# Moving more attention probability blocks to DMA transposes, with a third staging buffer and a rewritten selection of chunks

A Trainium2 kernel in raw Bass, reviewed for correctness before it was run.

## The reference

~~~python
import numpy as np
import jax
import jax.numpy as jnp
def _softmax(x, axis=-1):
    return jax.nn.softmax(x, axis=axis)
def _gelu(x):
    return jax.nn.gelu(x, approximate=True)
def _silu(x):
    return jax.nn.silu(x)
def _sigmoid(x):
    return jax.nn.sigmoid(x)
def _layernorm(x, axis=-1, eps=1e-05):
    m = jnp.mean(x, axis=axis, keepdims=True)
    v = jnp.var(x, axis=axis, keepdims=True)
    return (x - m) / jnp.sqrt(v + eps)
def _scatter_add(tgt, idx, src, axis=0):
    return tgt.at[idx].add(src)
def _segment_sum(src, seg, n):
    return jax.ops.segment_sum(src, seg, n)
kernel_name = 'mk_recurrent_d1_jaxref_r4_7fabcd'
def setup_inputs(seed: int=0):
    np.random.seed(seed)
    _w = jnp.asarray
    def _L0_attn_setup():
        import jax, jax.numpy as jnp
        import numpy as np
        B, S, D = (4, 512, 256)
        SCALE = 1.0 / np.sqrt(D)
        key = jax.random.key(seed)
        k1, k2, k3 = jax.random.split(key, 3)
        x = jax.random.normal(k1, (B, S, D), dtype=jnp.float32)
        bound = 1.0 / np.sqrt(D)
        W_qk = jax.random.uniform(k2, (D, D), minval=-bound, maxval=bound, dtype=jnp.float32)
        W_v = jax.random.uniform(k3, (D, D), minval=-bound, maxval=bound, dtype=jnp.float32)
        alibi_slope = jnp.full((1,), 0.5, dtype=jnp.float32)
        return {'x': x, 'W_qk': W_qk, 'W_v': W_v, 'alibi_slope': alibi_slope}
    _L0_attn_in = _L0_attn_setup()
    def _L0_ffn_setup():
        import math
        import jax, jax.numpy as jnp
        import numpy as np
        B, S, D, F, E = (8, 512, 256, 1024, 8)
        CAPACITY_FACTOR = 1.0
        key = jax.random.key(seed)
        k1, k2, k3, k4 = jax.random.split(key, 4)
        x = jax.random.normal(k1, (B, S, D), dtype=jnp.float32)
        Wr = jax.random.normal(k2, (D, E), dtype=jnp.float32) * (1.0 / math.sqrt(D))
        W1 = jax.random.normal(k3, (E, D, F), dtype=jnp.float32) * (1.0 / math.sqrt(D))
        W2 = jax.random.normal(k4, (E, F, D), dtype=jnp.float32) * (1.0 / math.sqrt(F))
        return {'x': x, 'Wr': Wr, 'W1': W1, 'W2': W2}
    _L0_ffn_in = _L0_ffn_setup()
    _d = {'L0_attn_x': _L0_attn_in['x'], 'L0_attn_W_qk': _L0_attn_in['W_qk'], 'L0_attn_W_v': _L0_attn_in['W_v'], 'L0_attn_alibi_slope': _L0_attn_in['alibi_slope'], 'L0_ffn_Wr': _L0_ffn_in['Wr'], 'L0_ffn_W1': _L0_ffn_in['W1'], 'L0_ffn_W2': _L0_ffn_in['W2']}
    _x0 = _d['L0_attn_x']
    _d['L0_attn_x'] = jax.random.normal(jax.random.fold_in(jax.random.key(seed), 1), (2, 2048, 256), dtype=_x0.dtype)
    del _x0
    return _d
def reference(L0_attn_x, L0_attn_W_qk, L0_attn_W_v, L0_attn_alibi_slope, L0_ffn_Wr, L0_ffn_W1, L0_ffn_W2):
    def _L0_attn_ref(x, W_qk, W_v, alibi_slope):
        import jax, jax.numpy as jnp
        import numpy as np
        B, S, D = (4, 512, 256)
        SCALE = 1.0 / np.sqrt(D)
        seq_len = x.shape[1]
        scores = jnp.einsum('bqe,bke->bqk', x @ W_qk, x) * SCALE
        kpos = jnp.arange(seq_len, dtype=x.dtype)[None, :]
        qpos = jnp.arange(seq_len, dtype=x.dtype)[:, None]
        scores = scores + (kpos - qpos) * alibi_slope[0]
        causal = qpos >= kpos
        scores = jnp.where(causal, scores, -jnp.inf)
        attn = jax.nn.softmax(scores, axis=-1)
        v = x @ W_v.T
        return jnp.einsum('bqk,bkd->bqd', attn, v)
    def _L0_ffn_ref(x, Wr, W1, W2):
        import math
        import jax, jax.numpy as jnp
        import numpy as np
        B, S, D, F, E = (8, 512, 256, 1024, 8)
        CAPACITY_FACTOR = 1.0
        b, s, d = x.shape
        t = b * s
        cap = max(math.ceil(t * CAPACITY_FACTOR / E), 1)
        xf = x.reshape(t, d)
        probs = jax.nn.softmax(xf.astype(jnp.float32) @ Wr, axis=-1)
        eidx = jnp.argmax(probs, axis=-1)
        p_tok = jnp.take_along_axis(probs, eidx[:, None], axis=1)[:, 0]
        onehot = jax.nn.one_hot(eidx, E, dtype=jnp.int32)
        rank_all = jnp.cumsum(onehot, axis=0) - onehot
        rank = jnp.take_along_axis(rank_all, eidx[:, None], axis=1)[:, 0]
        keep = rank < cap
        slot = jnp.where(keep, rank, cap)
        dispatch = jnp.zeros((E, cap + 1), dtype=jnp.int32).at[eidx, slot].set(jnp.arange(t, dtype=jnp.int32))
        valid = jnp.zeros((E, cap + 1), dtype=bool).at[eidx, slot].set(keep)
        dispatch = dispatch[:, :cap]
        valid = valid[:, :cap]
        xe = xf[dispatch]
        h = jnp.maximum(jnp.einsum('ecd,edf->ecf', xe, W1), 0.0)
        ye = jnp.einsum('ecf,efd->ecd', h, W2)
        pe = p_tok[dispatch]
        ye = ye * (pe * valid.astype(ye.dtype))[:, :, None]
        y = jnp.zeros((t, d), dtype=x.dtype).at[dispatch.reshape(-1)].add(ye.reshape(E * cap, d).astype(x.dtype))
        return y.reshape(b, s, d)
    x = L0_attn_x
    xn = _layernorm(x, axis=-1)
    s = _L0_attn_ref(xn, L0_attn_W_qk, L0_attn_W_v, L0_attn_alibi_slope)
    g = _silu(_L0_ffn_ref(xn, L0_ffn_Wr, L0_ffn_W1, L0_ffn_W2))
    x = x + s * g
    return x
_drawn_inputs = setup_inputs
def setup_inputs(seed=0):
    import zlib
    import numpy as np
    out = dict(_drawn_inputs(seed))
    spreads = {}
    factors = {'L0_attn_W_qk': 3.262}
    for name, (base, spread) in spreads.items():
        noise = np.random.default_rng([zlib.crc32(name.encode()), seed]).standard_normal(out[name].shape)
        drawn = base * np.exp(spread * noise) if base else spread * noise
        out[name] = jnp.asarray(drawn.astype(out[name].dtype))
    for name, factor in factors.items():
        out[name] = (out[name] * factor).astype(out[name].dtype)
    return out
~~~

## The kernel before

This version passed the check below.

Parts that the change does not touch are left out, as marked.

~~~python
from contextlib import ExitStack
import concourse.bass as bass
from concourse import mybir
P = 128
B, S, D = 2, 2048, 256
E, F = 8, 1024
T = B * S
CAP = T // E
KD = D // P
NT = S // P
TILES = B * NT
GT = 4
GTOK = GT * P
NG = NT // GT
GROUPS = B * NG
NF = F // P
SJ = CAP // P
ROW = D + 8
PCOL, TCOL = 0, 1
NOWHERE = float(1 << 20)
PIECE = 512
WCOLS = KD * F
PIECES = WCOLS // PIECE
X_UP = 2.0 ** 2
ACC_DOWN = 2.0 ** -8 / X_UP
W_TOP = 14
E_TOP = 4
UNDO = 2.0 ** 8
SM_SCALE = 2.0 ** -4
P_UP = 2.0 ** 14
VCOLS = D + 2
EPS = 1e-5
HALVED = 6
PICK, SPLIT, QRY, VAL = -2, -1, 0, KD
RANK = HALVED
UNITS = HALVED + 1
LATE = GROUPS - 1
REST = TILES - GT
HB = 4
NX = 3
LEAD = 2
SPLIT_AT = {1: (0, 1), 2: (2,), 3: (3,), 4: (4,), 5: (5,), 6: (6, 7)}
MAX_AT = {2: (0, 1), 3: (2, 3), 4: (4, 5), 5: (6, 7)}
# ... lines 44 to 47 left out
ALU = mybir.AluOpType
ACT = mybir.ActivationFunctionType
AX = mybir.AxisListType
def chunks(t):
    return t % NT // GT + 1 if 0 <= t < TILES else 0
def chunk_no(t, c):
    return sum(chunks(k) for k in range(t)) + c
def chunk_blocks(t, c):
    return GT if c < chunks(t) - 1 else t % GT + 1
def key_slot(b, g):
    return g if g else b * NG
def coming(t):
    return chunks(t + 1) if t + 1 != REST else 0
def left(t):
    return chunks(t - 1) if t != REST else 0
def layer_kernel(nc, x, w_qk, w_v, slope, w_r, w_e, out, slots, rows, tops, gates):
    with ExitStack() as ctx:
        def sb(name, shape, dt=F32):
            return ctx.enter_context(nc.sbuf_tensor(name, shape, dt))
        def sem(name):
            return ctx.enter_context(nc.semaphore(name))
        ident = sb("ident", [P, P])
        before = sb("before", [P, P], F16)
        ones = sb("ones", [P, P], F16)
        ranks = sb("ranks", [P, GT, E])
        bias = sb("bias", [P, S])
        slope_c = sb("slope_c", [P, 1])
        wqk_h = sb("wqk_h", [P, KD, D], F16)
        wqk_l = sb("wqk_l", [P, KD, D], F16)
        wvr_h = sb("wvr_h", [P, KD, D + E], F16)
        wvr_l = sb("wvr_l", [P, KD, D + E], F16)
        small_max = sb("small_max", [P, 3])
        small_row = sb("small_row", [3, 1])
# ... lines 81 to 94 left out
        xnr += [backs.rearrange("p j d -> p (j d)")[:, 0:GT * ROW].rearrange("p (j r) -> p j r", j=GT)]
        halves = [xnr[k][:, :, 0:D].bitcast(F16) for k in range(NX)]
        xn_h = [halves[k][:, :, 0:D] for k in range(NX)]
        xn_l = [halves[k][:, :, D:2 * D] for k in range(NX)]
# ... lines 99 to 107 left out
        rstd = [sb(f"rstd{k}", [P, GT]) for k in range(2)]
        xT = sb("xT", [P, NG + 1, GT, 2 * KD, P], F16)
        v_h = sb("v_h", [P, NG + 1, GT, VCOLS], F16)
        even = sb("even", [P, 4 * KD])
        v_l = sb("v_l", [P, NG + 1, GT, D], F16)
        qT_h = [sb(f"qT_h{k}", [P, KD, GTOK], F16) for k in range(2)]
        qT_l = [sb(f"qT_l{k}", [P, KD, GTOK], F16) for k in range(2)]
        logits = sb("logits", [P, 2, GT, E])
        lmax = sb("lmax", [P, GT])
# ... lines 117 to 120 left out
        kmax = sb("kmax", [P, GT])
        chosen = sb("chosen", [P, GT, E], F16)
        counts = sb("counts", [P, GT + 1, E])
        place = sb("place", [P, GT, E])
# ... lines 125 to 139 left out
        rinv = sb("rinv", [P, 2])
        pT = sb("pT", [P, 2, NT, 2, P], F16)
        wsmall = sc[:, 1, 0:3 * KD * D].rearrange("p (a k n) -> p a k n", a=3, k=KD)
        raw = sb("raw", [P, 2, WCOLS])
        wraw = [sc, raw]
        w_h = [sb(f"w_h{k}", [P, 2, WCOLS], F16) for k in range(2)]
        w_l = [sb(f"w_l{k}", [P, 2, WCOLS], F16) for k in range(2)]
        pmax = sb("pmax", [P, 2, PIECES])
        wmax = sb("wmax", [P, 2])
        wtop = sb("wtop", [P, 2])
        wrow = sb("wrow", [2, 1])
        wrep = sb("wrep", [2, P])
        wexp = sb("wexp", [P, 2])
        wup = [sb(f"wup{k}", [P, 2]) for k in range(2)]
        wdn = sb("wdn", [P, 2])
        ymul = [sb(f"ymul{k}", [P, 1]) for k in range(2)]
        xeT = [sb(f"xeT{k}", [P, 2 * KD, CAP], F16) for k in range(2)]
        enote = [sb(f"enote{k}", [P, SJ, ROW - D]) for k in range(2)]
        pk = [sb(f"pk{k}", [P, SJ]) for k in range(2)]
        get_idx = [sb(f"get_idx{k}", [P, SJ], U32) for k in range(2)]
        put_idx = [sb(f"put_idx{k}", [P, SJ], U32) for k in range(2)]
        hid_h = sb("hid_h", [P, HB, CAP], F16)
        hid_l = sb("hid_l", [P, HB, CAP], F16)
        gate = sb("gate", [P, SJ, D])
        wall = gate.rearrange("p j d -> p (j d)")[:, 0:2 * P]
        back = [[backs[:, j, :] for j in range(SJ)],
                [xg[j // 2].rearrange("p g d -> p (g d)")[:, j % 2 * 2 * D:(j % 2 + 1) * 2 * D] for j in range(SJ)]]
        p_rows = [sb(f"p_rows{k}", [P, GT, 2, P], F16) for k in range(2)]
        warm = sb("warm", [P, 5])
        root = sb("root", [P, GT])
        seed = [sb(f"seed{k}", [P, GT]) for k in range(2)]
        seed_sq = sb("seed_sq", [P, GT])
        seed_sqv = sb("seed_sqv", [P, GT])
        bank = [ctx.enter_context(nc.psum_tensor(f"bank{k}", [P, 512], F32)) for k in range(8)]
        sc_ps, tr_ps, pv_ps, aux = bank[0:2], bank[2:4], bank[4:6], bank[6:8]
        small_turn, small_back = bank[1][0:3, 0:P], bank[6][:, 0:3]
        x_ps = pv_ps
        w_turn, w_back = aux[0][0:2, 0:P], aux[1][:, 0:2]
        y_ps = [[bank[2 + 2 * k + j // 2][:, j % 2 * D:(j % 2 + 1) * D] for j in range(SJ)] for k in range(2)]
        x_in = [sem(f"x_in{k}") for k in range(2)]
        small_in = sem("small_in")
        slope_in = sem("slope_in")
        slots_empty = sem("slots_empty")
        out_first = [sem(f"out_first{k}") for k in range(2)]
        rows_x = [sem(f"rows_x{k}") for k in range(2)]
        rows_s = [sem(f"rows_s{k}") for k in range(2)]
# ... lines 186 to 223 left out
        xn_lo = sem("xn_lo")
        aux_full = sem("aux_full")
        aux_read = sem("aux_read")
        hi_made = sem("hi_made")
        logits_made = sem("logits_made")
        bias_rest = sem("bias_rest")
        below_made = sem("below_made")
        lexp_made = sem("lexp_made")
        chosen_made = sem("chosen_made")
        prob_set = sem("prob_set")
        slot_made = sem("slot_made")
        score_full = sem("score_full")
        score_read = sem("score_read")
        least_made = sem("least_made")
        exp_made = sem("exp_made")
        turned = sem("turned")
        pT_hi = sem("pT_hi")
        pT_lo = sem("pT_lo")
        pT_in = [sem(f"pT_in{k}") for k in range(2)]
        pv_full = sem("pv_full")
        s_made = sem("s_made")
        w_maxed = sem("w_maxed")
        w_put = sem("w_put")
        w_spread = sem("w_spread")
        w_turned = sem("w_turned")
        w_repeated = sem("w_repeated")
        w_told = sem("w_told")
        w_scaled = sem("w_scaled")
        w_hi = sem("w_hi")
        w_lo = sem("w_lo")
        idx_made = sem("idx_made")
        h_full = sem("h_full")
        h_hi = sem("h_hi")
        h_lo = sem("h_lo")
        y_full = sem("y_full")
        gate_made = sem("gate_made")
        gated = sem("gated")
# ... lines 261 to 267 left out
        x_g = x.rearrange("(g j p) d -> g p j d", p=P, j=GT)
        out_g = out.rearrange("(g j p) d -> g p j d", p=P, j=GT)
        rows_g = rows.rearrange("(g j p) d -> g p j d", p=P, j=GT)
        gates_e = gates.rearrange("(e j p) d -> e p j d", p=P, j=SJ)
        last_s, last_g, last_in = so[LATE % 2], so[1 - LATE % 2], xn
        slots_e = slots.rearrange("(e j p) d -> e p j d", p=P, j=SJ)
        slots_r = slots[:, 0:D].bitcast(F16).rearrange("(e r) d -> e r d", r=CAP)
        w_k = w_e.rearrange("e k p n -> e p k n")
        block = ctx.enter_context(nc.Block())
        def score_bank(t, n):
            return aux[n % 2] if t == REST else sc_ps[n % 2]
        def least(t):
            return cmin[:, t % 2, 0:1] if chunks(t) == 1 else rmin[:, t % 2:t % 2 + 1]
        def steps(t):
            return range(max(coming(t), chunks(t), left(t)))
        def last_step(t, c):
            return c == len(steps(t)) - 1
        def by_dma(t, c):
            if t in (REST - 1, TILES - 1):
                return False
            if chunks(t) == 4:
                return c == 1 if t == NT - 1 else c in ((1, 2) if t < NT else (0, 1, 2))
            return chunks(t) == 3 and c < 2
        def turn_no(t, c):
            return sum(not by_dma(k, m) for k in range(t) for m in range(chunks(k))) + sum(not by_dma(t, m) for m in range(c))
        def dma_no(t, c):
            return chunk_no(t, c) - turn_no(t, c)
        def chunk_cols(t, c):
            return slice(c * GTOK, c * GTOK + chunk_blocks(t, c) * P)
        def turned_halves(t, c):
            at = pT[:, t % 2, c * GT:c * GT + chunk_blocks(t, c), :, :]
            return at[:, :, 0, :], at[:, :, 1, :]
        def row_halves(t, c):
            k = dma_no(t, c) % 2
            return p_rows[k][:, :, 0, :], p_rows[k][:, :, 1, :]
        def in_blocks(ap):
            return ap.rearrange("p (b t) -> p b t", t=P)
        def units_after(t, c):
            g, j = t // GT + 1, t % GT
            first, last = c == 0, last_step(t, c)
            early = {0: [(1, QRY), (1, QRY + 1)], 1: [(1, VAL), (1, VAL + 1), (0, PICK)],
                     2: [(1, VAL + 2), (1, VAL + 3)], 3: [(0, RANK)] * first, 4: [(1, PICK)] * last,
                     5: [(1, RANK)] * last, 6: [(2, QRY), (2, QRY + 1)] * first + [(2, VAL), (2, VAL + 1)] * last,
                     7: [(2, VAL + 2), (2, VAL + 3)] * last, 8: [(2, PICK)] * first + [(2, RANK)] * (c == 1),
                     NT + GT: [(NG + 1, RANK)] * first}.get(t, [])
            if g >= LATE or t < 2 * GT:
                mine = []
            elif j == 0:
                mine = [QRY, QRY + 1] * last
            elif j < GT - 1:
                mine = [VAL + 2 * j - 2, VAL + 2 * j - 1] * last
            else:
                mine = [PICK] * first + [RANK] * (last and g != NG + 1)
            later = [(n, SPLIT) for n in SPLIT_TILE if (t, c) == (SPLIT_TILE[n], 1 if chunks(t) == GT else len(steps(t)) - 1)]
            end = {REST - 8: [SPLIT] * first,
                   REST - 5: [VAL, VAL + 1] * last,
                   REST - 4: [VAL + 2, VAL + 3] * first + [PICK] * (c == 1),
                   REST - 3: [RANK] * first,
                   REST - 2: [QRY, QRY + 1] * last}.get(t, [])
            return early + [(g, n) for n in mine] + later + [(LATE, n) for n in end]
        SPLIT_TILE = {2: 3, 3: 6, 4: 10, 5: 13, 6: 15}
        STATS_TILE = {4: 3, 8: 4, 11: 5, 13: 6, 14: 7}
        FIRST_MAX, FIRST_SCALE, FIRST_SPLIT = (9, 9, 9, 9, 10, 10, 10, 11), 12, (13, 13, 13, 14, 15, 20, 21, 22)
        SECOND_MAX = (25, 25, 26, 26, 26, 27, 27, 27)
        SECOND_LOAD = 23
        FIRST_ROWS = REST - 2
        in_order = [(0, n) for n in range(RANK)]
        in_order += [(g, n) for t in range(REST) for c in steps(t) for g, n in units_after(t, c) if n >= QRY]
        in_halves = [(g, n) for g, n in in_order if n < RANK]
        def unit_no(g, n):
            return in_order.index((g, n))
        def half_no(g, n):
            return in_halves.index((g, n))
        def part(n, t, c):
            tight = len(steps(t)) - (3 if coming(t) > chunks(t) else 2)
            free = [s for s in steps(t) if s != tight]
            calm = [s for s in free if PICK not in [m for _, m in units_after(t, s)]] or free
            return [k for k in range(n) if calm[k * len(calm) // n] == c]
        def ahead_of_low(t, c):
            return 0 < c == chunks(t) < coming(t)
        def share(tiles, t, c):
            at = [q for q in range(2 * PIECES) if tiles[q] == t]
# ... lines 350 to 367 left out
        def _(sp):
# ... lines 369 to 377 left out
            def turn(g):
                at = key_slot(g // NG, g % NG)
                if g > NG:
                    sp.wait_ge(score_full, chunk_no(NT, 0))
                for j in range(GT):
                    sp.wait_ge(xn_lo, rows_to(g))
# ... lines 384 to 397 left out
                sp.wait_ge(out_first[k], n)
                sp.wait_ge(rows_x[k], n)
                sp.dma_start(xg[k][:, :, :], x_g[g + 2]).then_inc(x_in[k], 16)
            def group_s(g):
                sp.wait_ge(s_made, g * GT + GT)
                sp.dma_start(rows_g[g][:, :, D:2 * D], so[g % 2][:, :, :]).then_inc(rows_s[g % 2], 16)
            def next_rows(e):
                k = e % 2
                if e >= 2:
                    sp.wait_ge(h_full, (e - 1) * NF)
                    sp.wait_ge(idx_made, e - 1)
                sp.dma_start(enote[k][:, :, :], slots_e[e][:, :, D:ROW]).then_inc(enote_in[k], 16)
                sp.dma_start_transpose(xeT[k][:, :, :], slots_r[e]).then_inc(xeT_in[k], 16)
            def chunk_turn(t, c):
                i = dma_no(t, c)
                sp.wait_ge(pT_lo, chunk_no(t, c) + 1)
                sp.wait_ge(pv_full, t - 1)
                sp.dma_start_transpose(pT[:, t % 2, c * GT:c * GT + GT, :, :].rearrange("p b h t -> p (b h) t"),
                                       p_rows[i % 2][:, :, :, :].rearrange("p b h t -> p (b h t)")
                                       ).then_inc(pT_in[i % 2], 16)
            def next_weights(e):
                k = e % 2
                sp.wait_ge(w_lo, (e - 1) * 2 * PIECES)
                sp.dma_start(wraw[k][:, :, :], w_k[e]).then_inc(w_in[k], 16)
            sp.wait_ge(small_in, 48)
            group_out(0)
            group_in(0)
            rows_of(0)
            for t in range(REST):
                g = t // GT
                if t % GT == 0 and g + 1 < LATE and g + 1 != NG + 1:
                    group_out(g + 1)
                if t % GT == 1:
                    if g + 1 <= NG:
                        group_in(g + 1)
                    if g:
                        group_s(g - 1)
                if t == 1:
                    rows_of(1)
                if t == 5:
                    sp.dma_start(raw[:, :, :], w_k[0]).then_inc(w_in[1], 16)
                if t == SPLIT_TILE[NG + 1]:
                    group_out(NG + 1)
                for c in steps(t):
                    if by_dma(t, c):
                        chunk_turn(t, c)
                if t == SPLIT_TILE[NG + 1]:
                    group_in(NG + 1)
                for n in (*SPLIT_TILE, LATE):
                    if t == {5: 14, LATE: REST - 8}.get(n, SPLIT_TILE.get(n)):
                        turn(n)
                if t == FIRST_SCALE - 1:
                    spread(0)
                if t == SECOND_LOAD:
                    sp.wait_ge(w_lo, 2 * PIECES)
                    sp.dma_start(raw[:, :, :], w_k[1]).then_inc(w_in[1], 16)
                if t == FIRST_ROWS:
                    for k in range(NX):
                        sp.wait_ge(slots_out[k], len(range(k, GROUPS, NX)) * GT * 16)
                    next_rows(0)
                    next_rows(1)
            spread(1)
            sp.wait_ge(turned, turn_no(REST, 0))
            sp.wait_ge(pT_lo, chunk_no(REST, 0))
            sp.dma_start(sc[:, :, :], w_k[2]).then_inc(w_in[0], 16)
            group_s(LATE - 1)
            def gates_out(e):
                sp.wait_ge(gate_made, (e + 1) * SJ + 2 * SJ)
                sp.dma_start(gates_e[e], gate[:, :, :]).then_inc(gates_put, 16)
            for e in range(E):
# ... lines 468 to 471 left out
                if e == E - 2:
                    sp.wait_ge(xn_lo, rows_to(LATE))
                    sp.dma_start(last_in[:, :, :], x_g[LATE]).then_inc(last_x, 16)
                gates_out(e)
            for t in range(REST, TILES):
                for c in steps(t):
                    if by_dma(t, c):
                        chunk_turn(t, c)
            for j in range(GT):
                if j < 2:
                    sp.wait_ge(mixed_pool, j + 1)
                else:
                    sp.wait_ge(mixed_dve, j - 1)
                sp.dma_start(out_g[LATE][:, j, :], last_s[:, j, :]).then_inc(out_last, 16)
            sp.wait_ge(out_last, GT * 16)
        @block.gpsimd
# ... lines 488 to 662 left out
        def _(dve):
# ... lines 664 to 914 left out
            def tile(t):
                for c in steps(t):
# ... lines 917 to 920 left out
                    for g, n in units_after(t, c):
                        if n == RANK:
                            unit(g, n)
                    if (t, c) == (SPLIT_TILE[2] + 1, 0):
                        split(2)
                    if c < chunks(t):
                        low(t, c)
                    if last_step(t, c) and left(t):
                        finish(t - 1)
                    for g, n in units_after(t, c):
                        if n != RANK and (g, n) != (2, SPLIT):
                            unit(g, n)
                    between(t, c)
# ... lines 934 to 953 left out
            def expert(e):
                k, o, more, far = e % 2, 1 - e % 2, e + 1 < E, e + 2 < E
                for f in range(NF):
                    if more or f + LEAD < NF:
                        hidden(e * NF + f + LEAD, f + LEAD)
                    if not more and f < 2:
                        score(REST, 2 * f)
                        score(REST, 2 * f + 1)
                    if f == 2:
                        take_rows(e)
                    if more:
                        if f == 0 and e:
                            repeat_top(e + 1)
                        if f == min(SPLIT_AT):
                            scale(e + 1, o)
                        for q in SPLIT_AT.get(f, ()):
                            split_low(wraw[o], e + 1, o, q)
                    if far:
                        if f == min(MAX_AT):
                            dve.wait_ge(w_in[k], e // 2 * 16 + (48 if k else 16))
                        for q in MAX_AT.get(f, ()):
                            largest(wraw[k], q)
            for e in range(E):
                expert(e)
            for t in range(REST, TILES):
                tile(t)
                if t == REST + 2:
                    dve.wait_ge(last_gates, GT * 16)
                    step(v.tensor_scalar(last_g[:, 2:GT, :], last_g[:, 2:GT, :], value_mul[:, 0:1], None, ALU.mult))
            finish(TILES - 1)
        @block.scalar
        def _(act):
            a_ = nc.scalar
            act.dma_start(wsmall[:, 1], w_v.rearrange("(k p) n -> p k n", p=P)).then_inc(small_in, 16)
            act.dma_start(xg[0][:, :, :], x_g[0]).then_inc(x_in[0], 16)
            act.wait_ge(small_in, 48)
            act.dma_start(xg[1][:, :, :], x_g[1]).then_inc(x_in[1], 16)
            act.wait_ge(consts_made, 1)
            def split(g):
                k = g % NX
                if g >= NX:
                    act.wait_ge(slots_out[k], g // NX * GT * 16)
                    if g - NX >= 2:
                        act.wait_ge(xT_in[k], turned_to(g - NX))
                act.wait_ge(xn_made, made_to(g))
                a_.activation(xn_h[k][:, :, :], xn[:, :, :], ACT.Copy, scale=X_UP).then_inc(xn_hi, 1)
            def chance(g):
                act.wait_ge(below_made, g + 1)
                a_.activation(lexp[:, :, :], below[:, :, :], ACT.Exp).then_inc(lexp_made, 1)
            def unit(g, n):
# ... lines 1004 to 1009 left out
                a, at = aux[u % 2], key_slot(g // NG, g % NG)
                act.wait_ge(aux_full, u + 1)
                if n < VAL:
                    a_.activation(qT_h[g % 2][:, n - QRY, :], a[:, :], ACT.Copy, scale=ACC_DOWN).then_inc(hi_made, 1)
                else:
                    if g >= 2 and n == VAL:
                        act.wait_ge(below_made, g - 1)
                    a_.activation(logits[:, g % 2, n - VAL, :], a[:, D:D + E], ACT.Copy, scale=logit_mul[:, 0:1]
                                  ).then_inc(logits_made, 1)
                    a_.activation(v_h[:, at, n - VAL, 0:D], a[:, 0:D], ACT.Copy, scale=ACC_DOWN).then_inc(hi_made, 1)
            def probs(t, cs):
                k = t % 2
                act.wait_ge(least_made, t + 1)
                for c in cs:
                    cols = slice(c * GTOK, c * GTOK + chunk_blocks(t, c) * P)
                    a_.activation(sc[:, k, cols], sc[:, k, cols], ACT.Exp, bias=least(t), scale=-1.0
                                  ).then_inc(exp_made, 1)
            def high(t, c):
                n, w = chunk_no(t, c), chunk_blocks(t, c) * P
                if by_dma(t, c):
                    i = dma_no(t, c)
                    act.wait_ge(exp_made, n + 1)
                    if i >= 2:
                        act.wait_ge(pT_in[i % 2], i // 2 * 16)
                    hi, _ = row_halves(t, c)
                    p = sc[:, t % 2, chunk_cols(t, c)]
                else:
                    act.wait_ge(turned, turn_no(t, c) + 1)
                    hi, _ = turned_halves(t, c)
                    p = tr_ps[n % 2][:, 0:w]
                a_.activation(hi, in_blocks(p), ACT.Copy, scale=P_UP).then_inc(pT_hi, 1)
            def split_high(buf, e, k, q):
                m, cols = piece(q)
                act.wait_ge(w_scaled, e + 1)
                a_.activation(w_h[k][:, m, cols], buf[:, m, cols], ACT.Copy, scale=wup[k][:, m:m + 1]
                              ).then_inc(w_hi, 1)
            def hidden(m, f):
                act.wait_ge(h_full, m + 1)
                a_.activation(hid_h[:, f % HB, :], sc_ps[f % 2][:, :], ACT.Relu).then_inc(h_hi, 1)
            def small_highs():
                a_.activation(wvr_h[:, :, D:D + E], wsmall[:, 2, :, 0:E], ACT.Copy, scale=small_up[:, 2:3]
                              ).then_inc(small_hi, 1)
                for k in range(KD):
                    act.wait_ge(wv_turned, k + 1)
                    a_.activation(wvr_h[:, k, 0:D], tr_ps[k][:, 0:D], ACT.Copy, scale=small_up[:, 1:2]
                                  ).then_inc(small_hi, 1)
            def turned_high(g, h):
                act.wait_ge(x_turned, 2 * g + h + 1)
                hi, _ = tile_rows(g, h)
                a_.activation(hi, turned_tiles(h), ACT.Copy, scale=X_UP).then_inc(xT_hi, 1)
            def roots(g):
                act.wait_ge(var_made, var_to(g))
                a_.activation(root[:, :], var[g][:, :], ACT.Sqrt).then_inc(root_made, 1)
            def mean(j):
                act.wait_ge(x_in[1], 16)
                a_.activation(so[0][:, j, :], xg[1][:, j, :], ACT.Copy, scale=1.0 / D, accum_out=mv[1][:, j, 0:1]
                              ).then_inc(mean_made, 1)
            def square(j):
                act.wait_ge(mean_made, j - 1)
                a_.activation(so[1][:, j, :], xg[1][:, j, :], ACT.Square, bias=mv[1][:, j, 0:1], scale=-1.0,
                              accum_out=mv[1][:, j, 1:2]).then_inc(square_made, 1)
# ... lines 1071 to 1073 left out
            square(2)
            act.wait_ge(small_scaled, 1)
            a_.activation(wqk_h[:, :, :], wsmall[:, 0], ACT.Copy, scale=small_up[:, 0:1]).then_inc(small_hi, 1)
            mean(3)
            turned_high(0, 0)
            turned_high(0, 1)
            square(3)
            act.dma_start(slots.rearrange("(k p) r -> p k r", p=P),
                          empty[:, :].unsqueeze(1).to_broadcast([P, T // P, ROW])).then_inc(slots_empty, 16)
            small_highs()
# ... lines 1084 to 1094 left out
            def tile(t):
                for c in steps(t):
                    if c < chunks(t):
                        high(t, c)
                    if (t, c) == (REST, 1):
                        a_.activation(warm[:, 3:4], empty[:, 0:1], ACT.Exp)
                    ahead = min(coming(t), 2) if last_step(t, c) and (c or t % GT != 1) else 0
                    if ahead:
                        probs(t + 1, range(ahead))
# ... lines 1104 to 1106 left out
                    for q in share(FIRST_SPLIT, t, c):
                        split_high(raw, 0, 0, q)
                    if last_step(t, c) and ahead < coming(t):
                        probs(t + 1, range(ahead, coming(t)))
                    for g, n in units_after(t, c):
                        if n == PICK:
                            chance(g)
            for t in range(REST):
                tile(t)
            act.wait_ge(consts_made, 1)
            a_.activation(warm[:, 0:1], empty[:, 0:1], ACT.Silu)
            for f in range(LEAD):
                hidden(f, f)
            def expert(e):
                k, o, more = e % 2, 1 - e % 2, e + 1 < E
                for f in range(NF):
                    if more or f + LEAD < NF:
                        hidden(e * NF + f + LEAD, f + LEAD)
                    if not more and f == 1:
                        a_.activation(warm[:, 1:2], empty[:, 0:1], ACT.Exp)
                    if not more and f in (2, 3):
                        probs(REST, range(2 * f - 4, 2 * f - 2))
                    if not more and f == 4:
                        a_.activation(warm[:, 2:3], empty[:, 0:1], ACT.Silu)
                    if more:
                        for q in SPLIT_AT.get(f, ()):
                            split_high(wraw[o], e + 1, o, q)
                act.wait_ge(idx_made, e + 1)
                if e:
                    act.wait_ge(gates_put, e * 16)
                for j in range(SJ):
                    act.wait_ge(y_full, e * (SJ // 2) + j // 2 + 1)
                    act.wait_ge(done_made, e * SJ + SJ)
                    a_.activation(gate[:, j, :], y_ps[k][j], ACT.Silu, scale=pk[k][:, j:j + 1]).then_inc(gate_made, 1)
            for e in range(E):
                expert(e)
            for t in range(REST, TILES):
                tile(t)
        @block.tensor
        def _(pe):
# ... lines 1147 to 1150 left out
            def unit(g, n):
# ... lines 1152 to 1155 left out
                if u >= 2:
                    pe.wait_ge(aux_read, u - 1)
                if n == (VAL if g == LATE else QRY):
                    if g < 2:
                        pe.wait_ge(xT_lo, 2 * g + 2 if g else 1)
# ... lines 1161 to 1164 left out
                if n < VAL:
                    cols = slice((n - QRY) * P, (n - QRY + 1) * P)
                    for j in [slice(0, 2), slice(2, GT)] if g == 0 else [slice(0, GT)]:
                        if g == 0 and j.start:
                            pe.wait_ge(xT_lo, 2)
                        for d in range(KD):
# ... lines 1171 to 1191 left out
            def score(t, c):
                n, m, w, g = chunk_no(t, c), chunk_blocks(t, c), chunk_blocks(t, c) * P, t // GT
                at = key_slot(t // NT, c)
                if c == 0 and t % GT == 0:
                    pe.wait_ge(aux_read, unit_no(g, VAL - 1) + 1)
                if n >= 2:
                    pe.wait_ge(score_read, n - 1)
                rows_ = slice(t % GT * P, (t % GT + 1) * P)
                for d in range(KD):
                    last = product(score_bank(t, n)[:, 0:w], qT_h[g % 2][:, d, rows_], qT_l[g % 2][:, d, rows_],
                                   xT[:, at, 0:m, d, :], xT[:, at, 0:m, KD + d, :], d == 0, d == KD - 1)
                last.then_inc(score_full, 1)
            def turn(t, c):
                n = chunk_no(t, c)
                pe.wait_ge(exp_made, n + 1)
                if n >= 2:
                    pe.wait_ge(pT_lo, n - 1)
                for q in range(chunk_blocks(t, c)):
                    col = c * GTOK + q * P
                    last = pe.transpose(tr_ps[n % 2][:, q * P:(q + 1) * P], sc[:, t % 2, col:col + P], ident[:, :])
                last.then_inc(turned, 1)
            def values(t, c):
                n, at = chunk_no(t, c), key_slot(t // NT, c)
                if by_dma(t, c):
                    i = dma_no(t, c)
                    pe.wait_ge(pT_in[i % 2], i // 2 * 16 + 16)
                else:
                    pe.wait_ge(pT_lo, n + 1)
                if c == chunks(t) - 1:
                    pe.wait_ge(aux_read, unit_no(t // GT, VAL + t % GT) + 1)
                if c == 0 and t >= 2:
                    pe.wait_ge(s_made, t - 1)
                for q in range(chunk_blocks(t, c)):
                    kb = c * GT + q
                    p_h, p_l = pT[:, t % 2, kb, 0, :], pT[:, t % 2, kb, 1, :]
                    pe.matmul(pv_ps[t % 2][:, 0:D + 1], p_h, v_h[:, at, q, 0:D + 1],
                              start=kb == 0, stop=False)
                    pe.matmul(pv_ps[t % 2][:, 0:D], p_h, v_l[:, at, q, :], start=False, stop=False)
                    last = pe.matmul(pv_ps[t % 2][:, 0:D + 1], p_l, v_h[:, at, q, 0:D + 1],
                                     start=False, stop=kb == t % NT)
                if c == chunks(t) - 1:
                    last.then_inc(pv_full, 1)
            def up(e, f, k, first=False):
                if f == 0:
# ... lines 1236 to 1244 left out
            def down(e, f, k, tiles=range(SJ)):
# ... lines 1246 to 1250 left out
                for j in tiles:
                    rows_ = slice(j * P, (j + 1) * P)
                    last = product(y_ps[k][j], hid_h[:, f % HB, rows_], hid_l[:, f % HB, rows_],
                                   w_h[k][:, 1, cols], w_l[k][:, 1, cols], f == 0 and j % 2 == 0, f == NF - 1, True)
                    if f == NF - 1 and j % 2:
                        last.then_inc(y_full, 1)
            def warm_up(n):
# ... lines 1258 to 1294 left out
            def tile(t):
                for c in steps(t):
                    if c < coming(t):
                        score(t + 1, c)
                    if c < left(t):
                        values(t - 1, c)
                    if c < chunks(t) and not by_dma(t, c):
                        turn(t, c)
                    for g, n in units_after(t, c):
# ... lines 1304 to 1307 left out
            up(0, 0, 0, True)
            for c in range(chunks(REST - 1)):
                values(REST - 1, c)
            up(0, 1, 0, True)
            pe.wait_ge(s_made, REST)
            def expert(e):
                k, o, more = e % 2, 1 - e % 2, e + 1 < E
                for f in range(NF):
                    if f + LEAD < NF:
                        up(e, f + LEAD, k)
                    elif more:
                        up(e + 1, f + LEAD - NF, o)
                    if not more and f < 2:
                        if f == 0:
                            pe.wait_ge(w_scaled, E)
                        score(REST, 2 * f)
                        score(REST, 2 * f + 1)
                    if more or f < NF - LEAD:
                        down(e, f, k)
                    if more and e and f == 1:
                        pe.wait_ge(w_repeated, e)
                        pe.wait_ge(w_scaled, e + 1)
                        pe.transpose(w_back, wrep[:, :], ident[0:2, 0:2]).then_inc(w_told, 1)
                    if e + 2 < E and f == NF - 1:
                        pe.wait_ge(w_maxed, e + 3)
                        if e:
# ... lines 1334 to 1348 left out
def kernel(**inputs):
# ... lines 1350 to 1362 left out
    args = [nc.dram_tensor(n, a.shape, mybir.dt.from_np(a.dtype), kind="ExternalInput").ap()
            for n, a in arrays.items()]
    args.append(nc.dram_tensor("out_0", (T, D), F32, kind="ExternalOutput").ap())
    args.append(nc.dram_tensor("slots", (T, ROW), F32).ap())
    args.append(nc.dram_tensor("rows", (REST * P, 2 * D), F32).ap())
    args.append(nc.dram_tensor("tops", (E + 1, 3 * P), F32).ap())
    args.append(nc.dram_tensor("gates", (T, D), F32).ap())
# ... lines 1370 to 1373 left out
~~~

## The change

The change moves more 512-column probability chunks off the TensorE transpose path and onto DMA transposes, mainly in the second batch (tiles 20 to 31). A third row-staging buffer is laid over the upper half of `hid_h`, which is idle during attention, and a third completion semaphore lets three transposes be in flight. `by_dma` is rewritten to take every full four-block chunk in tiles 20 to 26 and 28 to 30. The key transposes of groups 4 and 5 move one tile later through `TURN_TILE`.

~~~diff
--- before.py
+++ after.py
@@ -163,9 +163,10 @@
         gate = sb("gate", [P, SJ, D])
         wall = gate.rearrange("p j d -> p (j d)")[:, 0:2 * P]
         back = [[backs[:, j, :] for j in range(SJ)],
                 [xg[j // 2].rearrange("p g d -> p (g d)")[:, j % 2 * 2 * D:(j % 2 + 1) * 2 * D] for j in range(SJ)]]
-        p_rows = [sb(f"p_rows{k}", [P, GT, 2, P], F16) for k in range(2)]
+        p_rows = [sb(f"p_rows{k}", [P, GT, 2, P], F16) for k in range(NX - 1)]
+        p_rows += [hid_h[:, HB - 2:HB, :].rearrange("p f t -> p (f t)").rearrange("p (b h t) -> p b h t", b=GT, h=2)]
         warm = sb("warm", [P, 5])
         root = sb("root", [P, GT])
         seed = [sb(f"seed{k}", [P, GT]) for k in range(2)]
         seed_sq = sb("seed_sq", [P, GT])
@@ -238,9 +239,9 @@
         exp_made = sem("exp_made")
         turned = sem("turned")
         pT_hi = sem("pT_hi")
         pT_lo = sem("pT_lo")
-        pT_in = [sem(f"pT_in{k}") for k in range(2)]
+        pT_in = [sem(f"pT_in{k}") for k in range(NX)]
         pv_full = sem("pv_full")
         s_made = sem("s_made")
         w_maxed = sem("w_maxed")
         w_put = sem("w_put")
@@ -282,13 +283,13 @@
             return range(max(coming(t), chunks(t), left(t)))
         def last_step(t, c):
             return c == len(steps(t)) - 1
         def by_dma(t, c):
-            if t in (REST - 1, TILES - 1):
+            if chunk_blocks(t, c) < GT:
                 return False
-            if chunks(t) == 4:
-                return c == 1 if t == NT - 1 else c in ((1, 2) if t < NT else (0, 1, 2))
-            return chunks(t) == 3 and c < 2
+            if t < NT:
+                return c == 1 if t == NT - 1 else c in {3: (0, 1), 4: (1, 2)}.get(chunks(t), ())
+            return c in {REST - 1: (0,), TILES - 1: (0, 1)}.get(t, steps(t) if t >= NT + GT else ())
         def turn_no(t, c):
             return sum(not by_dma(k, m) for k in range(t) for m in range(chunks(k))) + sum(not by_dma(t, m) for m in range(c))
         def dma_no(t, c):
             return chunk_no(t, c) - turn_no(t, c)
@@ -297,9 +298,9 @@
         def turned_halves(t, c):
             at = pT[:, t % 2, c * GT:c * GT + chunk_blocks(t, c), :, :]
             return at[:, :, 0, :], at[:, :, 1, :]
         def row_halves(t, c):
-            k = dma_no(t, c) % 2
+            k = dma_no(t, c) % NX
             return p_rows[k][:, :, 0, :], p_rows[k][:, :, 1, :]
         def in_blocks(ap):
             return ap.rearrange("p (b t) -> p b t", t=P)
         def units_after(t, c):
@@ -325,8 +326,9 @@
                    REST - 3: [RANK] * first,
                    REST - 2: [QRY, QRY + 1] * last}.get(t, [])
             return early + [(g, n) for n in mine] + later + [(LATE, n) for n in end]
         SPLIT_TILE = {2: 3, 3: 6, 4: 10, 5: 13, 6: 15}
+        TURN_TILE = {2: 3, 3: 6, 4: 11, 5: 15, 6: 15, LATE: REST - 8}
         STATS_TILE = {4: 3, 8: 4, 11: 5, 13: 6, 14: 7}
         FIRST_MAX, FIRST_SCALE, FIRST_SPLIT = (9, 9, 9, 9, 10, 10, 10, 11), 12, (13, 13, 13, 14, 15, 20, 21, 22)
         SECOND_MAX = (25, 25, 26, 26, 26, 27, 27, 27)
         SECOND_LOAD = 23
@@ -412,10 +414,10 @@
                 i = dma_no(t, c)
                 sp.wait_ge(pT_lo, chunk_no(t, c) + 1)
                 sp.wait_ge(pv_full, t - 1)
                 sp.dma_start_transpose(pT[:, t % 2, c * GT:c * GT + GT, :, :].rearrange("p b h t -> p (b h) t"),
-                                       p_rows[i % 2][:, :, :, :].rearrange("p b h t -> p (b h t)")
-                                       ).then_inc(pT_in[i % 2], 16)
+                                       p_rows[i % NX][:, :, :, :].rearrange("p b h t -> p (b h t)")
+                                       ).then_inc(pT_in[i % NX], 16)
             def next_weights(e):
                 k = e % 2
                 sp.wait_ge(w_lo, (e - 1) * 2 * PIECES)
                 sp.dma_start(wraw[k][:, :, :], w_k[e]).then_inc(w_in[k], 16)
@@ -442,10 +444,10 @@
                     if by_dma(t, c):
                         chunk_turn(t, c)
                 if t == SPLIT_TILE[NG + 1]:
                     group_in(NG + 1)
-                for n in (*SPLIT_TILE, LATE):
-                    if t == {5: 14, LATE: REST - 8}.get(n, SPLIT_TILE.get(n)):
+                for n in TURN_TILE:
+                    if t == TURN_TILE[n]:
                         turn(n)
                 if t == FIRST_SCALE - 1:
                     spread(0)
                 if t == SECOND_LOAD:
@@ -1028,10 +1030,10 @@
                 n, w = chunk_no(t, c), chunk_blocks(t, c) * P
                 if by_dma(t, c):
                     i = dma_no(t, c)
                     act.wait_ge(exp_made, n + 1)
-                    if i >= 2:
-                        act.wait_ge(pT_in[i % 2], i // 2 * 16)
+                    if i >= NX:
+                        act.wait_ge(pT_in[i % NX], i // NX * 16)
                     hi, _ = row_halves(t, c)
                     p = sc[:, t % 2, chunk_cols(t, c)]
                 else:
                     act.wait_ge(turned, turn_no(t, c) + 1)
@@ -1213,9 +1215,9 @@
             def values(t, c):
                 n, at = chunk_no(t, c), key_slot(t // NT, c)
                 if by_dma(t, c):
                     i = dma_no(t, c)
-                    pe.wait_ge(pT_in[i % 2], i // 2 * 16 + 16)
+                    pe.wait_ge(pT_in[i % NX], i // NX * 16 + 16)
                 else:
                     pe.wait_ge(pT_lo, n + 1)
                 if c == chunks(t) - 1:
                     pe.wait_ge(aux_read, unit_no(t // GT, VAL + t % GT) + 1)
~~~

## The check

The check is the build for the chip, then a run in the instruction-level simulator with its race detector on. The run must end, and the outputs must be finite and agree with the reference within bounds. The ways it can end:

A. it passes
B. a data race: two accesses to the same memory (SBUF, PSUM or DRAM) that nothing orders, a PSUM bank conflict among them
C. a semaphore race: a wait that different increments can meet, or an increment or clear that is not ordered with a wait and can change what the wait sees
D. deadlock or hang: instructions wait on each other for ever, whether the build finds the cycle, the simulator stops, or the run times out
E. NaN or inf turns up in an output or on the way
F. wrong values: finite, but they differ from the reference by more than the check allows
G. a read of memory that was never written or still holds another tile's data, or an access out of bounds
H. the build refuses the kernel: no space, an operand or instruction that the hardware rules do not allow, or a check of the builder such as low-precision accumulation
I. the chip stops the program with an error

## The review, before the run

**Staging buffers.** `p_rows[2]` is `hid_h[:, 2:4, :]`, which is 2 x 512 = 1024 fp16 per partition. That equals `GT*2*P`, is contiguous, and starts 2048 bytes into `hid_h`. ACT reuses a buffer only after `act.wait_ge(pT_in[i % NX], i // NX * 16)`, so transpose i-3 has landed. Safe.

**`hid_h` overlay.**
- The last attention use before the experts is i=26, chunk (27,0). PE waits for it in `values(27, 0)` before `up(0, 2)`, and ACT writes `hid_h` slot 2 only after that `h_full`.
- On the way back, ACT waits for the last `y_full` before `high(28, 2)`, i=29. Both directions are ordered if the `pT_in` counts are right.

**Turn order.** `turn(4)` at t=11 and `turn(5)` at t=15 still precede their first QRY units in tiles 12 and 16. No cycle was found.

**Selection, tile by tile.**
- For t<16 the set is unchanged: tiles 8-11 c 0,1; tiles 12-14 c 1,2; tile 15 c 1. That gives i=0..14.
- The new set has tiles 20, 21, 22 c 0 (i=15,16,17), tile 23 c 0,1 (18,19), tile 24 c 0,1 (20,21), and so on.
- PE, ACT and DVE guard with `c < chunks(t)`, and `turn_no` sums over `range(chunks(k))`.
- The SP loop has no such guard: `for c in steps(t): if by_dma(t, c): chunk_turn(t, c)`. The old `by_dma` never accepted c >= chunks(t). The new one falls back to `steps(t)`, which also covers the next tile's chunks.

**Tile 23, the place that deserves the least trust.**
- `chunks(23)` is 2 and `coming(23)` is `chunks(24)` = 3, so `steps(23)` is range(3).
- For c=2, `chunk_blocks(23, 2)` takes the else branch: `t % GT + 1` = 4. The guard `chunk_blocks(t, c) < GT` therefore does not reject it, and `2 in steps(23)` is true.
- SP issues `chunk_turn(23, 2)` for a chunk that does not exist. Tiles 20-22 escape because `coming(t)` is 2, so `steps(t)` stops at their real chunks. Tiles 27 and 31 have explicit tuples.

**What the extra transpose does.**
- `chunk_no(23, 2)` equals `chunk_no(24, 0)`, so `dma_no` is 20 for both. It waits for `low(24, 0)`, reads `p_rows[2]`, writes `pT[:, 1, 8:12]`, and adds 16 to `pT_in[2]`.
- After the raw weight load, SP issues the real `chunk_turn(24, 0)`. It reads the same buffer, writes `pT[:, 0, 0:4]`, and adds another 16 to `pT_in[2]`.
- Earlier increments of `pT_in[2]` come from i=2,5,8,11,14,17, which is 96. `values(24, 0)` waits for 20//3*16+16 = 112.
- The extra transpose can meet that wait alone, or increments of both can mix. SP never observes `pT_in[2]` between the two. The Trainium skill's DMA page, "DMA: Bandwidth & Descriptors", says two DMAs in flight on one semaphore make an intermediate value meaningless, and that one queue does not order their completion.

**Consequences.**
- PE may read `pT[:, 0, 0:4]` before the real transpose writes it.
- `high(25, 1)`, i=23, also waits for 112, and may overwrite `p_rows[2]` while the real transpose reads it.
- Every later wait on `pT_in[2]` is 16 too lenient.

**Deadlock.** SP blocks in t=23 until `low(24, 0)`. That needs score, exp and high of tile 24, none of which waits for later SP work. Transposes 18 and 19 are already issued, and the second weight load is first used at tile 25. Extra increments only loosen waits. No hang.

**Build and bounds.** `pT[:, 1, 8:12]` is in range and the shapes match, so nothing is refused.

**Numerics.** The fp16 hi/lo split is unchanged.

**Which report comes first.** Two unordered increments on `pT_in[2]` around the wait for 112 make a semaphore race. It shows no later than the PE wait, and the data race on `pT` needs the matmul after it. If same-queue DMAs counted as ordered, the `pT` data race would be named instead.

Chances: A 4%, B 27%, C 58%, D 4%, E 1%, F 4%, G 1%, H 1%, I 0%.

Forecast: C

## The result

The version failed with a semaphore race.

~~~text
SemaphoreRace: PE (I-5375) waits for semaphore $183 pT_in2 >= 112, which can be met by SP (I-239) (incremented it to 112) and also by SP (I-244) (incremented it to 128): on hardware the wait may pass after either.
~~~

## The repair

A later version passed the same check. Against the failing version:

~~~diff
--- before.py
+++ after.py
@@ -234,19 +234,19 @@
         prob_set = sem("prob_set")
         slot_made = sem("slot_made")
         score_full = sem("score_full")
         score_read = sem("score_read")
         least_made = sem("least_made")
         exp_made = sem("exp_made")
         turned = sem("turned")
         pT_hi = sem("pT_hi")
         pT_lo = sem("pT_lo")
-        pT_in = [sem(f"pT_in{k}") for k in range(NX)]
+        pT_in = [[sem(f"pT_in{k}_{c}") for c in range(NG)] for k in range(2)]
         pv_full = sem("pv_full")
         s_made = sem("s_made")
         w_maxed = sem("w_maxed")
         w_put = sem("w_put")
         w_spread = sem("w_spread")
         w_turned = sem("w_turned")
         w_repeated = sem("w_repeated")
         w_told = sem("w_told")
         w_scaled = sem("w_scaled")
@@ -287,18 +287,21 @@
             if chunk_blocks(t, c) < GT:
                 return False
             if t < NT:
                 return c == 1 if t == NT - 1 else c in {3: (0, 1), 4: (1, 2)}.get(chunks(t), ())
             return c in {REST - 1: (0,), TILES - 1: (0, 1)}.get(t, steps(t) if t >= NT + GT else ())
         def turn_no(t, c):
             return sum(not by_dma(k, m) for k in range(t) for m in range(chunks(k))) + sum(not by_dma(t, m) for m in range(c))
         def dma_no(t, c):
             return chunk_no(t, c) - turn_no(t, c)
+        in_rows = [(t, c) for t in range(TILES) for c in range(chunks(t)) if by_dma(t, c)]
+        def landed(t, c):
+            return sum(by_dma(k, c) for k in range(t % 2, t + 1, 2)) * 16
         def chunk_cols(t, c):
             return slice(c * GTOK, c * GTOK + chunk_blocks(t, c) * P)
         def turned_halves(t, c):
             at = pT[:, t % 2, c * GT:c * GT + chunk_blocks(t, c), :, :]
             return at[:, :, 0, :], at[:, :, 1, :]
         def row_halves(t, c):
             k = dma_no(t, c) % NX
             return p_rows[k][:, :, 0, :], p_rows[k][:, :, 1, :]
         def in_blocks(ap):
@@ -405,24 +408,24 @@
                 sp.dma_start(rows_g[g][:, :, D:2 * D], so[g % 2][:, :, :]).then_inc(rows_s[g % 2], 16)
             def next_rows(e):
                 k = e % 2
                 if e >= 2:
                     sp.wait_ge(h_full, (e - 1) * NF)
                     sp.wait_ge(idx_made, e - 1)
                 sp.dma_start(enote[k][:, :, :], slots_e[e][:, :, D:ROW]).then_inc(enote_in[k], 16)
                 sp.dma_start_transpose(xeT[k][:, :, :], slots_r[e]).then_inc(xeT_in[k], 16)
             def chunk_turn(t, c):
-                i = dma_no(t, c)
+                k = dma_no(t, c) % NX
                 sp.wait_ge(pT_lo, chunk_no(t, c) + 1)
                 sp.wait_ge(pv_full, t - 1)
                 sp.dma_start_transpose(pT[:, t % 2, c * GT:c * GT + GT, :, :].rearrange("p b h t -> p (b h) t"),
-                                       p_rows[i % NX][:, :, :, :].rearrange("p b h t -> p (b h t)")
-                                       ).then_inc(pT_in[i % NX], 16)
+                                       p_rows[k][:, :, :, :].rearrange("p b h t -> p (b h t)")
+                                       ).then_inc(pT_in[t % 2][c], 16)
             def next_weights(e):
                 k = e % 2
                 sp.wait_ge(w_lo, (e - 1) * 2 * PIECES)
                 sp.dma_start(wraw[k][:, :, :], w_k[e]).then_inc(w_in[k], 16)
             sp.wait_ge(small_in, 48)
             group_out(0)
             group_in(0)
             rows_of(0)
             for t in range(REST):
@@ -1023,22 +1026,22 @@
                 k = t % 2
                 act.wait_ge(least_made, t + 1)
                 for c in cs:
                     cols = slice(c * GTOK, c * GTOK + chunk_blocks(t, c) * P)
                     a_.activation(sc[:, k, cols], sc[:, k, cols], ACT.Exp, bias=least(t), scale=-1.0
                                   ).then_inc(exp_made, 1)
             def high(t, c):
                 n, w = chunk_no(t, c), chunk_blocks(t, c) * P
                 if by_dma(t, c):
-                    i = dma_no(t, c)
                     act.wait_ge(exp_made, n + 1)
-                    if i >= NX:
-                        act.wait_ge(pT_in[i % NX], i // NX * 16)
+                    if dma_no(t, c) >= NX:
+                        b, m = in_rows[dma_no(t, c) - NX]
+                        act.wait_ge(pT_in[b % 2][m], landed(b, m))
                     hi, _ = row_halves(t, c)
                     p = sc[:, t % 2, chunk_cols(t, c)]
                 else:
                     act.wait_ge(turned, turn_no(t, c) + 1)
                     hi, _ = turned_halves(t, c)
                     p = tr_ps[n % 2][:, 0:w]
                 a_.activation(hi, in_blocks(p), ACT.Copy, scale=P_UP).then_inc(pT_hi, 1)
             def split_high(buf, e, k, q):
                 m, cols = piece(q)
@@ -1209,20 +1212,19 @@
                 if n >= 2:
                     pe.wait_ge(pT_lo, n - 1)
                 for q in range(chunk_blocks(t, c)):
                     col = c * GTOK + q * P
                     last = pe.transpose(tr_ps[n % 2][:, q * P:(q + 1) * P], sc[:, t % 2, col:col + P], ident[:, :])
                 last.then_inc(turned, 1)
             def values(t, c):
                 n, at = chunk_no(t, c), key_slot(t // NT, c)
                 if by_dma(t, c):
-                    i = dma_no(t, c)
-                    pe.wait_ge(pT_in[i % NX], i // NX * 16 + 16)
+                    pe.wait_ge(pT_in[t % 2][c], landed(t, c))
                 else:
                     pe.wait_ge(pT_lo, n + 1)
                 if c == chunks(t) - 1:
                     pe.wait_ge(aux_read, unit_no(t // GT, VAL + t % GT) + 1)
                 if c == 0 and t >= 2:
                     pe.wait_ge(s_made, t - 1)
                 for q in range(chunk_blocks(t, c)):
                     kb = c * GT + q
                     p_h, p_l = pT[:, t % 2, kb, 0, :], pT[:, t % 2, kb, 1, :]
~~~

## Which parts matter

Each of these was run through the same check:

- only the part of the repair at lines 296 to 296 (from `def chunk_cols(t, c):`) of the failing version: failed with a semaphore race, as before

## Why

**Fault.** `by_dma` answers True for a chunk that does not exist, and the SP loop acts on it.

- Tile 23 has `chunks(23)` = 2 and `coming(23)` = `chunks(24)` = 3, so `steps(23)` is range(3).
- `chunk_blocks(23, 2)` takes the else branch, `t % GT + 1` = 4, so `if chunk_blocks(t, c) < GT:` lets it through.
- The fallback `steps(t) if t >= NT + GT else ()` contains 2.
- PE, ACT and DVE guard with `c < chunks(t)`. SP has only `for c in steps(t):` and `if by_dma(t, c):`, so it issues `chunk_turn(23, 2)`.

**Counts.** Tiles 8 to 15 give transposes 0 to 14, tiles 20, 21 and 22 give 15 to 17, and tile 23 gives 18 and 19. `dma_no(23, 2)` and `dma_no(24, 0)` are both 20, because `turn_no` sums only real chunks of earlier tiles. Both transposes therefore read `p_rows[2]` and increment `pT_in[2]`.

Transposes 2, 5, 8, 11, 14 and 17 bring `pT_in[2]` to 96. The extra one makes it 112 and the real one 128. The only PE wait for 112 on `pT_in[2]` is in `values(24, 0)`: 20 // 3 * 16 + 16.

**Instruction numbers.** If each wait and each DMA is one instruction, SP emits after the extra transpose:
- the `w_lo` wait and the load into `raw`, at `SECOND_LOAD` = 23;
- the `pT_lo` wait, the `pv_full` wait and the transpose of (24, 0).

That is five later, which matches I-239 and I-244. The next real user of `pT_in[2]`, (25, 1), would be eleven after (24, 0).

**Order.** Both transposes wait for the same `pT_lo` value, and no wait on `pT_in[2]` lies between them. Normally ACT's `act.wait_ge(pT_in[i % NX], i // NX * 16)` separates two uses of one semaphore, since the refill needs the earlier landing. Here one fill is transposed twice, so that guard is not in between. The rotation itself was accepted in the version before: there (28, 0) and (28, 2) shared a semaphore within one tile, and it passed.

**Repair.** The semaphores become one per tile parity and chunk column.
- The extra transpose now increments `pT_in[1][2]`, and (24, 0) increments `pT_in[0][0]`. `values(24, 0)` waits for `landed(24, 0)` = 80, from tiles 8, 10, 20, 22 and 24, which only its own transpose can complete.
- For real chunks, two uses of one semaphore are at least two tiles apart. `sp.wait_ge(pv_full, t - 1)` already puts PE's earlier wait before the later increment.
- `landed` tests `by_dma(k, c)` without a chunk bound, so it counts the extra transpose. `landed(29, 2)` is 48, from tiles 13, 23 and 29, and matches the increments.

The increment in `chunk_turn` and the waits in `high` and `values` work together. `in_rows` only lets ACT name the transpose three earlier. `k = dma_no(t, c) % NX` selects the same buffer as before. The run with only the two new definitions failed as before, as expected of definitions that nothing uses.

**Cure or not.** The ambiguous wait is cured, but its cause remains: `by_dma` and the SP loop are untouched, so the extra transpose is still issued. It still reads `p_rows[2]` and writes `pT[:, 1, 8:12]`. Before `high(25, 1)` refills that buffer, ACT waits, of these two transposes, only for (24, 0), on another semaphore. The run passed, which would fit a checker that takes the later SP transpose as implying the earlier, but nothing printed says so.

A smaller repair is to guard the SP loop with `c < chunks(t)`. It is not run, and the evidence does not settle whether it passes alone.

## On a chip

Yes, harm is possible in the failing version: PE may pass the wait for 112 on the extra transpose and read `pT[:, 0, 0:4]` before tile 24's data has landed, giving wrong sums without an error. This rests on the code and on the Trainium skill's page "DMA: Bandwidth & Descriptors", which reports stale data when two DMAs in flight share one semaphore. How often the timing would allow it is not run.

## The review in hindsight

The review was right. The deciding step was to test `by_dma` at the c values that SP passes: "The SP loop has no such guard" came out of comparing its loop with the other engines, and "`t % GT + 1` = 4" showed why the size test lets chunk (23, 2) through. The wait for 112 that it worked out, and the two increments of 16 on `pT_in[2]` that follow 96, agree with the tool's message, which names 112 and 128.

One sentence is not settled: "If same-queue DMAs counted as ordered, the `pT` data race would be named instead." It was not derived. Even with ordered completion, the wait for 112 would pass after the extra transpose alone; which report the checker would then give is not shown. The repaired version bears on it: it still issues the extra transpose ahead of an overwrite of `p_rows[2]` and passed, so the checker may well order those DMAs.

## What to carry to other kernels

When a predicate is widened, evaluate it over the ranges of every caller, not only over valid items: one engine's loop may run further than its peers' and issue work that nobody consumes. Compare the guards around the same call on each engine, and test size helpers at indices past the end. When a running number selects both buffer and semaphore, check that no two DMAs get the same number, and that a wait separates two increments of one semaphore, wherever a wait for one of them can also be met by the other.
